# Rebalancing a grouped graph-attention layer across ScalarE, VectorE and GpSimd: value evacuation, early softmax of the second graph, and the high part of the MLP hidden layer

A Trainium2 kernel in raw Bass, reviewed for correctness before it was run.

## The reference

~~~python
import numpy as np
import jax
import jax.numpy as jnp
def _softmax(x, axis=-1):
    return jax.nn.softmax(x, axis=axis)
def _gelu(x):
    return jax.nn.gelu(x, approximate=True)
def _silu(x):
    return jax.nn.silu(x)
def _sigmoid(x):
    return jax.nn.sigmoid(x)
def _layernorm(x, axis=-1, eps=1e-05):
    m = jnp.mean(x, axis=axis, keepdims=True)
    v = jnp.var(x, axis=axis, keepdims=True)
    return (x - m) / jnp.sqrt(v + eps)
def _scatter_add(tgt, idx, src, axis=0):
    return tgt.at[idx].add(src)
def _segment_sum(src, seg, n):
    return jax.ops.segment_sum(src, seg, n)
kernel_name = 'mk_adj_seq_d1_adj_r2_b36a2c'
def setup_inputs(seed: int=0):
    np.random.seed(seed)
    _w = jnp.asarray
    def _rec_inputs():
        import jax
        import jax.numpy as jnp
        _gk = jax.random.key(seed)
        x = -0.0005207 + 1.001 * jax.random.normal(jax.random.fold_in(_gk, 1), (64, 128, 256), jnp.float32)
        _a = jax.random.bernoulli(jax.random.fold_in(_gk, 2), 0.0625, (64, 128, 128))
        adj = _a
        return (x, adj)
    x, adj = _rec_inputs()
    def _L0_gnn_setup():
        import jax, jax.numpy as jnp
        import numpy as np
        HIDDEN = 256
        HEADS = 8
        HEAD_DIM = HIDDEN // HEADS
        D_FF = 4 * HIDDEN
        NEG = -1000000000.0
        def _layernorm(x, g, b, eps=1e-05):
            mu = jnp.mean(x, axis=-1, keepdims=True)
            var = jnp.var(x, axis=-1, keepdims=True)
            return (x - mu) * jax.lax.rsqrt(var + eps) * g + b
        key = jax.random.key(seed)
        ks = jax.random.split(key, 16)
        B, S = (2, 1024)
        s = 1.0 / np.sqrt(HIDDEN)
        inp = {'x': jax.random.normal(ks[0], (B, S, HIDDEN), dtype=jnp.float32), 'adj_mask': jax.random.bernoulli(ks[1], 0.5, (B, S, S)), 'ln1_g': jnp.ones((HIDDEN,), jnp.float32), 'ln1_b': jnp.zeros((HIDDEN,), jnp.float32), 'ln2_g': jnp.ones((HIDDEN,), jnp.float32), 'ln2_b': jnp.zeros((HIDDEN,), jnp.float32), 'Wq': jax.random.uniform(ks[2], (HIDDEN, HIDDEN), jnp.float32, -s, s), 'bq': jnp.zeros((HIDDEN,), jnp.float32), 'Wk': jax.random.uniform(ks[3], (HIDDEN, HIDDEN), jnp.float32, -s, s), 'bk': jnp.zeros((HIDDEN,), jnp.float32), 'Wv': jax.random.uniform(ks[4], (HIDDEN, HIDDEN), jnp.float32, -s, s), 'bv': jnp.zeros((HIDDEN,), jnp.float32), 'Wo': jax.random.uniform(ks[5], (HIDDEN, HIDDEN), jnp.float32, -s, s), 'bo': jnp.zeros((HIDDEN,), jnp.float32), 'W1': jax.random.uniform(ks[6], (HIDDEN, D_FF), jnp.float32, -s, s), 'b1': jnp.zeros((D_FF,), jnp.float32), 'W2': jax.random.uniform(ks[7], (D_FF, HIDDEN), jnp.float32, -1.0 / np.sqrt(D_FF), 1.0 / np.sqrt(D_FF)), 'b2': jnp.zeros((HIDDEN,), jnp.float32)}
        return inp
    _L0_gnn_all = _L0_gnn_setup()
    _L0_gnn_in = {k: v for k, v in _L0_gnn_all.items() if k in ('ln1_g', 'ln1_b', 'ln2_g', 'ln2_b', 'Wq', 'bq', 'Wk', 'bk', 'Wv', 'bv', 'Wo', 'bo', 'W1', 'b1', 'W2', 'b2')}
    del _L0_gnn_all
    return {'x': x, 'adj': adj, 'L0_gnn_ln1_g': _L0_gnn_in['ln1_g'], 'L0_gnn_ln1_b': _L0_gnn_in['ln1_b'], 'L0_gnn_ln2_g': _L0_gnn_in['ln2_g'], 'L0_gnn_ln2_b': _L0_gnn_in['ln2_b'], 'L0_gnn_Wq': _L0_gnn_in['Wq'], 'L0_gnn_bq': _L0_gnn_in['bq'], 'L0_gnn_Wk': _L0_gnn_in['Wk'], 'L0_gnn_bk': _L0_gnn_in['bk'], 'L0_gnn_Wv': _L0_gnn_in['Wv'], 'L0_gnn_bv': _L0_gnn_in['bv'], 'L0_gnn_Wo': _L0_gnn_in['Wo'], 'L0_gnn_bo': _L0_gnn_in['bo'], 'L0_gnn_W1': _L0_gnn_in['W1'], 'L0_gnn_b1': _L0_gnn_in['b1'], 'L0_gnn_W2': _L0_gnn_in['W2'], 'L0_gnn_b2': _L0_gnn_in['b2']}
def reference(x, adj, L0_gnn_ln1_g, L0_gnn_ln1_b, L0_gnn_ln2_g, L0_gnn_ln2_b, L0_gnn_Wq, L0_gnn_bq, L0_gnn_Wk, L0_gnn_bk, L0_gnn_Wv, L0_gnn_bv, L0_gnn_Wo, L0_gnn_bo, L0_gnn_W1, L0_gnn_b1, L0_gnn_W2, L0_gnn_b2):
    import jax
    import jax.numpy as jnp
    def _L0_gnn_ref(x, adj_mask, ln1_g, ln1_b, ln2_g, ln2_b, Wq, bq, Wk, bk, Wv, bv, Wo, bo, W1, b1, W2, b2):
        import jax, jax.numpy as jnp
        import numpy as np
        HIDDEN = 256
        HEADS = 8
        HEAD_DIM = HIDDEN // HEADS
        D_FF = 4 * HIDDEN
        NEG = -1000000000.0
        def _layernorm(x, g, b, eps=1e-05):
            mu = jnp.mean(x, axis=-1, keepdims=True)
            var = jnp.var(x, axis=-1, keepdims=True)
            return (x - mu) * jax.lax.rsqrt(var + eps) * g + b
        B, S, H = x.shape
        nx = _layernorm(x, ln1_g, ln1_b)
        q = (nx @ Wq + bq).reshape(B, S, HEADS, HEAD_DIM)
        k = (nx @ Wk + bk).reshape(B, S, HEADS, HEAD_DIM)
        v = (nx @ Wv + bv).reshape(B, S, HEADS, HEAD_DIM)
        scores = jnp.einsum('bqhd,bkhd->bhqk', q, k) / np.sqrt(HEAD_DIM)
        scores = jnp.where(adj_mask[:, None, :, :], scores, NEG)
        attn = jax.nn.softmax(scores, axis=-1)
        out = jnp.einsum('bhqk,bkhd->bqhd', attn, v).reshape(B, S, H)
        out = out @ Wo + bo
        x = x + out
        nx = _layernorm(x, ln2_g, ln2_b)
        mlp = jax.nn.gelu(nx @ W1 + b1, approximate=False) @ W2 + b2
        return x + mlp
    x = _L0_gnn_ref(x, adj, L0_gnn_ln1_g, L0_gnn_ln1_b, L0_gnn_ln2_g, L0_gnn_ln2_b, L0_gnn_Wq, L0_gnn_bq, L0_gnn_Wk, L0_gnn_bk, L0_gnn_Wv, L0_gnn_bv, L0_gnn_Wo, L0_gnn_bo, L0_gnn_W1, L0_gnn_b1, L0_gnn_W2, L0_gnn_b2)
    return x
_drawn_inputs = setup_inputs
def setup_inputs(seed=0):
    import zlib
    import numpy as np
    out = dict(_drawn_inputs(seed))
    spreads = {'L0_gnn_ln1_g': (1.0, 0.547),
     'L0_gnn_ln1_b': (0.0, 0.1),
     'L0_gnn_ln2_g': (1.0, 0.2),
     'L0_gnn_ln2_b': (0.0, 0.382),
     'L0_gnn_bq': (0.0, 0.8),
     'L0_gnn_bk': (0.0, 0.8),
     'L0_gnn_bv': (0.0, 0.1),
     'L0_gnn_bo': (0.0, 0.1),
     'L0_gnn_b1': (0.0, 0.1),
     'L0_gnn_b2': (0.0, 0.1)}
    factors = {}
    for name, (base, spread) in spreads.items():
        noise = np.random.default_rng([zlib.crc32(name.encode()), seed]).standard_normal(out[name].shape)
        drawn = base * np.exp(spread * noise) if base else spread * noise
        out[name] = jnp.asarray(drawn.astype(out[name].dtype))
    for name, factor in factors.items():
        out[name] = (out[name] * factor).astype(out[name].dtype)
    return out
~~~

## The kernel before

This version passed the check below.

~~~python
from contextlib import ExitStack
import concourse.bass as bass
from concourse import mybir
F32 = mybir.dt.float32
F32R = mybir.dt.float32r
I32 = mybir.dt.int32
U8 = mybir.dt.uint8
ALU = mybir.AluOpType
ACT = mybir.ActivationFunctionType
P = 128
G = 4
HEADS = 8
EPS = 1e-5
MASKED = 1e30
RSQRT_GUESS = 1597463007.0
NEWTON = 3
RS_PARTS = 1 + NEWTON
RS_STEPS = 5 + 3 * NEWTON
BANK_COLS = 512
TA, TB, WA, WB = 4, 5, 6, 7
XT = 2
UP_BANKS = (WA, WB, TA, TB, 0, 1, 2, 3)
def wait(eng, sem, value):
    if isinstance(value, int) and value <= 0:
        return
    eng.wait_ge(sem, value)
def hold_for(eng, sem, value, passed):
    if isinstance(value, int):
        return wait(eng, sem, value)
    eng.wait_ge(sem, value)
    eng.sem_inc(passed, 1)
def graph_layer(nc, x, adj, ln1_g, ln1_b, ln2_g, ln2_b, Wq, bq, Wk, bk, Wv, bv, Wo, bo, W1, b1, W2, b2, out):
    B, S, H = x.shape
    FF = W1.shape[1]
    NG = B // G
    D = H // HEADS
    KC = H // P
    FC = FF // P
    R = P // D
    TOK = G * P
    SCALE = float(D) ** -0.5
    assert S == P and D == 32 and TOK == BANK_COLS and KC == 2
    with ExitStack() as ctx:
        def sb(name, shape, dt=F32):
            return ctx.enter_context(nc.sbuf_tensor(name, shape, dt))
        def sem(name):
            return ctx.enter_context(nc.semaphore(name))
        ps = ctx.enter_context(nc.psum_tensor("ps", [P, 8, BANK_COLS], F32))
        w_hi = sb("w_hi", [P, 4, KC, H], F32R)
        w_lo = sb("w_lo", [P, 4, KC, H], F32R)
        w1_hi = sb("w1_hi", [P, KC, FF], F32R)
        w1_lo = sb("w1_lo", [P, KC, FF], F32R)
        w2_hi = sb("w2_hi", [P, FC, H], F32R)
        w2_lo = sb("w2_lo", [P, FC, H], F32R)
        stage_a = sb("stage_a", [P, 4, KC, H])
        stage_b = sb("stage_b", [P, KC, FF])
        stage_c = sb("stage_c", [P, FC, H])
        g1c, b1c, g2c, b2c = (sb(n, [P, KC]) for n in ("g1c", "b1c", "g2c", "b2c"))
        bqkv = sb("bqkv", [P, 3, KC])
        bff = sb("bff", [P, FC])
        qkv_bias = sb("qkv_bias", [P, 3, KC])
        ff_bias = sb("ff_bias", [P, FC])
        v_bias_wide = sb("v_bias_wide", [P, KC, P])
        bo_row = sb("bo_row", [P, H])
        b2_row = sb("b2_row", [P, H])
        o_bias_row = sb("o_bias_row", [P, H])
        ident = sb("ident", [P, P])
        x_in = sb("x_in", [P, G, H])
        adj_in = sb("adj_in", [P, G, S], U8)
        mask = sb("mask", [P, G, S])
        x_res = sb("x_res", [P, G, H])
        x_hat = sb("x_hat", [P, G, H])
        xT_hi = sb("xT_hi", [P, KC, TOK], F32R)
        xT_lo = sb("xT_lo", [P, KC, TOK], F32R)
        qT = sb("qT", [P, KC, TOK])
        kT = sb("kT", [P, KC, TOK])
        v_sb = sb("v_sb", [P, G, H])
        masked = sb("masked", [P, 2, HEADS, S])
        row_max = sb("row_max", [P, 2, HEADS])
        neg_max = sb("neg_max", [P, 2, HEADS])
        prob = sb("prob", [P, 2, HEADS, S])
        row_sum = sb("row_sum", [P, 2, HEADS])
        inv_sum = sb("inv_sum", [P, 2, HEADS])
        prob_n = sb("prob_n", [P, 2, HEADS, S])
        pT = sb("pT", [P, HEADS, S])
        oT_hi = sb("oT_hi", [P, KC, P], F32R)
        oT_lo = sb("oT_lo", [P, KC, P], F32R)
        x2 = sb("x2", [P, G, H])
        x2_res = sb("x2_res", [P, G, H])
        x2_hat = sb("x2_hat", [P, G, H])
        x2T_hi = sb("x2T_hi", [P, KC, TOK], F32R)
        x2T_lo = sb("x2T_lo", [P, KC, TOK], F32R)
        h_f32 = sb("h_f32", [P, 2, TOK])
        h_hi = sb("h_hi", [P, FC, TOK], F32R)
        h_lo = sb("h_lo", [P, FC, TOK], F32R)
        y_out = sb("y_out", [P, G, H])
        st = [sb(f"st{n}", [P, G, 6]) for n in (1, 2)]
        mv = [sb(f"mv{n}", [P, G, 2]) for n in (1, 2)]
        neg_mu = [sb(f"neg_mu{n}", [P, G]) for n in (1, 2)]
        rstd = [sb(f"rstd{n}", [P, G]) for n in (1, 2)]
        rs_tmp = [[sb(f"rs_{t}{n}", [P, G]) for t in ("var_eps", "neg_half", "a")] for n in (1, 2)]
        half_bits = sb("half_bits", [P, G], I32)
        wa_in, wb_in, wc_in, vec_in = (sem(n) for n in ("wa_in", "wb_in", "wc_in", "vec_in"))
        x_loaded, adj_loaded, y_stored = (sem(n) for n in ("x_loaded", "adj_loaded", "y_stored"))
        ident_ready, bias_mm, bias_ready, wide_ready, orow_mm, orow_ready, w_ready, fold = (
            sem(n) for n in ("ident_ready", "bias_mm", "bias_ready", "wide_ready", "orow_mm", "orow_ready",
                             "w_ready", "fold"))
        ff_bias_ready = sem("ff_bias_ready")
        pe_xT, pe_qk, pe_v, pe_score, pe_pT, pe_pv, pe_wo, pe_x2T, pe_w1, pe_w2 = (
            sem(n) for n in ("pe_xT", "pe_qk", "pe_v", "pe_score", "pe_pT", "pe_pv", "pe_wo", "pe_x2T",
                             "pe_w1", "pe_w2"))
        xT_hi_ok, qk_ok, exp_ok, x2T_hi_ok, h_f32_ok, h_hi_ok, pT_a_ok, oT_hi_ok = (
            sem(n) for n in ("xT_hi_ok", "qk_ok", "exp_ok", "x2T_hi_ok", "h_f32_ok", "h_hi_ok", "pT_a_ok",
                             "oT_hi_ok"))
        xT_lo_ok, v_ok, max_ok, neg_max_ok, inv_ok, x2T_lo_ok, h_lo_ok, pT_b_ok, oT_lo_ok, x2_ok, y_ok = (
            sem(n) for n in ("xT_lo_ok", "v_ok", "max_ok", "neg_max_ok", "inv_ok", "x2T_lo_ok", "h_lo_ok",
                             "pT_b_ok", "oT_lo_ok", "x2_ok", "y_ok"))
        x2_hat_b_ok = sem("x2_hat_b_ok")
        stats_ok = [sem(f"stats{n}_ok") for n in (1, 2)]
        mv_ok = [sem(f"mv{n}_ok") for n in (1, 2)]
        rs_step = [sem(f"rs_step{n}") for n in (1, 2)]
        prob_n_ok, x_hat_ok, x_res_ok, x2_res_ok, x2_hat_a_ok, mask_ok = (
            sem(n) for n in ("prob_n_ok", "x_hat_ok", "x_res_ok", "x2_res_ok", "x2_hat_a_ok", "mask_ok"))
        pool_passed, dve_passed = sem("pool_passed"), sem("dve_passed")
        block = ctx.enter_context(nc.Block())
        @block.sync
        def _(sp):
            def load_group(i, first_graph):
                wait(sp, x_hat_ok, i * G)
                wait(sp, x_res_ok, i * G)
                wait(sp, mask_ok, i)
                sp.dma_start(x_in[:, :, :], x[bass.ds(first_graph, G)].rearrange("g p d -> p g d")).then_inc(x_loaded, 16)
                sp.dma_start(adj_in[:, :, :], adj[bass.ds(first_graph, G)].rearrange("g p d -> p g d")).then_inc(adj_loaded, 16)
            def store_group(m, first_graph):
                for j in range(G):
                    wait(sp, y_ok, 1 + m * G + (j + 1))
                    sp.dma_start(out[bass.ds(first_graph + j, 1)].rearrange("g p d -> p (g d)"),
                                 y_out[:, j, :]).then_inc(y_stored, 16)
            sp.sem_inc(y_stored, 1)
            sp.sem_inc(y_ok, 1)
            load_group(0, 0)
            for n, w in enumerate((Wq, Wk, Wv, Wo)):
                sp.dma_start(stage_a[:, n, :, :], w.rearrange("(c p) n -> p c n", p=P)).then_inc(wa_in, 16)
            sp.dma_start(stage_b[:, :, :], W1.rearrange("(c p) n -> p c n", p=P)).then_inc(wb_in, 16)
            sp.dma_start(stage_c[:, :, :], W2.rearrange("(c p) n -> p c n", p=P)).then_inc(wc_in, 16)
            load_group(1, G)
            with sp.Fori(1, NG - 1) as i:
                ahead = sp.snap(i * G + G)
                behind = [sp.snap(i * G - G + j) for j in range(G)]
                load_group(i + 1, ahead)
                for j in range(G):
                    sp.wait_ge(y_ok, 1 + i * G - G + (j + 1))
                    sp.dma_start(out[bass.ds(behind[j], 1)].rearrange("g p d -> p (g d)"),
                                 y_out[:, j, :]).then_inc(y_stored, 16)
            store_group(NG - 2, (NG - 2) * G)
            store_group(NG - 1, (NG - 1) * G)
            sp.wait_ge(y_stored, 1 + 16 * B)
        @block.tensor
        def _(pe):
            def split_mm(dst, pairs, before_lo=lambda: None):
                passes = [p for sh, sl, mh, ml in pairs for p in ((sh, mh), (sl, mh))]
                passes += [(sh, ml) for sh, sl, mh, ml in pairs]
                for n, (s, m) in enumerate(passes):
                    if n == 2 * len(pairs):
                        before_lo()
                    last = pe.matmul(dst, s, m, start=(n == 0), stop=(n == len(passes) - 1))
                return last
            def transpose_group(src, bank, done):
                for c in range(KC):
                    for j in range(G):
                        last = pe.transpose(ps[:, bank + c, j * P:(j + 1) * P], src[:, j, c * P:(c + 1) * P], ident[:, :])
                    last.then_inc(done, 1)
            def transpose_x(i):
                wait(pe, x_hat_ok, i * G + G)
                transpose_group(x_hat, XT, pe_xT)
            def q_k(i, products):
                for b in products:
                    n, c = divmod(b, KC)
                    cols = slice(c * P, (c + 1) * P)
                    if b == 0:
                        wait(pe, xT_hi_ok, i * KC + KC)
                        wait(pe, max_ok, i * G * KC)
                    split_mm(ps[:, b, :],
                             [(w_hi[:, n, k, cols], w_lo[:, n, k, cols], xT_hi[:, k, :], xT_lo[:, k, :])
                              for k in range(KC)], lambda: wait(pe, xT_lo_ok, i * KC + KC)).then_inc(pe_qk, 1)
            def values(i, graphs):
                for j in graphs:
                    if j == 0:
                        wait(pe, x2_ok, i * G)
                    if j == 1:
                        wait(pe, y_ok, 1 + i * G - G)
                    rows = slice(j * P, (j + 1) * P)
                    split_mm(ps[:, (WA, WB, TA, TB)[j], 0:H],
                             [(xT_hi[:, k, rows], xT_lo[:, k, rows], w_hi[:, 2, k, :], w_lo[:, 2, k, :])
                              for k in range(KC)]).then_inc(pe_v, 1)
            def scores(i, j):
                if j == 0:
                    wait(pe, qk_ok, i * 4 + 4)
                else:
                    wait(pe, max_ok, i * G * KC + j * KC)
                    if j == 2:
                        wait(pe, h_hi_ok, i * FC)
                rows = slice(j * P, (j + 1) * P)
                for c in range(KC):
                    for r in range(R):
                        part = slice(r * D, (r + 1) * D)
                        last = pe.matmul(ps[:, r, c * P:(c + 1) * P], qT[part, c, rows], kT[part, c, rows],
                                         start=True, stop=True)
                last.then_inc(pe_score, 1)
            def transpose_probs(i, j):
                if j == 0:
                    wait(pe, v_ok, i * G + G)
                    wait(pe, h_hi_ok, i * FC - 4)
                else:
                    wait(pe, oT_hi_ok, i * G + j)
                    wait(pe, oT_lo_ok, i * G + j)
                for c in range(KC):
                    wait(pe, prob_n_ok, i * G * KC + (j * KC + c + 1))
                    for r in range(R):
                        last = pe.transpose(ps[:, TA + c, r * P:(r + 1) * P], prob_n[:, j % 2, c * R + r, :], ident[:, :])
                    last.then_inc(pe_pT, 1)
            def attend(i, j):
                wait(pe, pT_a_ok, i * G + (j + 1))
                wait(pe, pT_b_ok, i * G + (j + 1))
                for c in range(KC):
                    for r in range(R):
                        h = c * R + r
                        last = pe.matmul(ps[r * D:(r + 1) * D, TA, c * P:(c + 1) * P], v_sb[:, j, h * D:(h + 1) * D],
                                         pT[:, h, :], start=True, stop=True)
                last.then_inc(pe_pv, 1)
            def project(i, j):
                wait(pe, oT_hi_ok, i * G + (j + 1))
                wait(pe, oT_lo_ok, i * G + (j + 1))
                wait(pe, x2_ok, i * G + j)
                split_mm(ps[:, WA, 0:H], [(oT_hi[:, k, :], oT_lo[:, k, :], w_hi[:, 3, k, :], w_lo[:, 3, k, :])
                                          for k in range(KC)]).then_inc(pe_wo, 1)
            def mlp_transpose(m, v_read):
                wait(pe, v_ok, v_read)
                wait(pe, x2_hat_a_ok, m * 2 + 2)
                wait(pe, x2_hat_b_ok, m * 2 + 2)
                transpose_group(x2_hat, TA, pe_x2T)
            def mlp_up(m, scores_read):
                wait(pe, x2T_hi_ok, m * KC + KC)
                for f in range(FC):
                    cols = slice(f * P, (f + 1) * P)
                    if f == 4:
                        wait(pe, max_ok, scores_read)
                    split_mm(ps[:, UP_BANKS[f], :],
                             [(w1_hi[:, k, cols], w1_lo[:, k, cols], x2T_hi[:, k, :], x2T_lo[:, k, :])
                              for k in range(KC)], lambda: wait(pe, x2T_lo_ok, m * KC + KC)).then_inc(pe_w1, 1)
            def mlp_down(m, j, half=None):
                rows = slice(j * P, (j + 1) * P)
                passes = [p for f in range(FC) for p in ((h_hi[:, f, rows], w2_hi[:, f, :]),
                                                         (h_hi[:, f, rows], w2_lo[:, f, :]),
                                                         (h_lo[:, f, rows], w2_hi[:, f, :]))]
                first, end = {None: (0, 3 * FC), 0: (0, 3 * FC // 2), 1: (3 * FC // 2, 3 * FC)}[half]
                if first == 0:
                    wait(pe, y_ok, 1 + m * G + j)
                    if j == 0:
                        wait(pe, h_hi_ok, m * FC + 2)
                for n in range(first, end):
                    if j == 0 and n % 3 == 0 and n > 3:
                        wait(pe, h_hi_ok, m * FC + (n // 3 + 1))
                    if j == 0 and n % 3 == 2:
                        wait(pe, h_lo_ok, m * FC + (n // 3 + 1))
                    last = pe.matmul(ps[:, WB, 0:H], *passes[n], start=(n == 0), stop=(n == 3 * FC - 1))
                if end == 3 * FC:
                    last.then_inc(pe_w2, 1)
            def body(i, with_mlp, with_next):
                m = i - 1
                q_k(i, (0,))
                if with_mlp:
                    project(m, G - 1)
                q_k(i, (1, 2, 3))
                values(i, (0, 1))
                scores(i, 0)
                values(i, (2, 3))
                if with_mlp:
                    mlp_transpose(m, i * G + G)
                scores(i, 1)
                if with_mlp:
                    mlp_up(m, i * G * KC + 2 * KC)
                for j in range(G):
                    last = j == G - 1
                    if with_mlp and last:
                        mlp_down(m, j, 0)
                    transpose_probs(i, j)
                    if j >= 1:
                        project(i, j - 1)
                    if with_next and last:
                        transpose_x(i + 1)
                    if with_mlp:
                        mlp_down(m, j, 1 if last else None)
                    attend(i, j)
                    if j + 2 < G:
                        scores(i, j + 2)
            pe.wait_ge(ident_ready, 2)
            transpose_x(0)
            pe.wait_ge(wa_in, 64)
            pe.wait_ge(vec_in, 16 * 10)
            for n in range(3):
                for c in range(KC):
                    for k in range(KC):
                        last = pe.matmul(ps[:, TA, n * KC + c:n * KC + c + 1], stage_a[:, n, k, c * P:(c + 1) * P],
                                         b1c[:, k:k + 1], start=(k == 0), stop=(k == KC - 1))
            last.then_inc(bias_mm, 1)
            pe.wait_ge(wide_ready, 1)
            for k in range(KC):
                last = pe.matmul(ps[:, TB, 0:H], v_bias_wide[:, k, :], stage_a[:, 3, k, :], start=(k == 0), stop=(k == KC - 1))
            last.then_inc(orow_mm, 1)
            pe.wait_ge(w_ready, 7)
            pe.wait_ge(orow_ready, 1)
            body(0, False, True)
            pe.wait_ge(w_ready, 11)
            for f in range(FC):
                for k in range(KC):
                    last = pe.matmul(ps[:, WB, f:f + 1], stage_b[:, k, f * P:(f + 1) * P], b2c[:, k:k + 1],
                                     start=(k == 0), stop=(k == KC - 1))
            last.then_inc(bias_mm, 1)
            pe.wait_ge(ff_bias_ready, 1)
            with pe.Fori(1, NG - 1) as i:
                body(i, True, True)
            body(NG - 1, True, False)
            project(NG - 1, G - 1)
            mlp_transpose(NG - 1, NG * G)
            pe.wait_ge(x2_ok, NG * G)
            pe.wait_ge(y_ok, 1 + (NG - 1) * G)
            mlp_up(NG - 1, NG * G * KC)
            for j in range(G):
                mlp_down(NG - 1, j)
        @block.scalar
        def _(act):
            def copy_T(i, hi, bank, mm_done, done):
                for c in range(KC):
                    wait(act, mm_done, i * KC + (c + 1))
                    act.copy(hi[:, c, :], ps[:, bank + c, :]).then_inc(done, 1)
            def q_k(i):
                for n, dst in enumerate((qT, kT)):
                    for c in range(KC):
                        wait(act, pe_qk, i * 4 + (n * KC + c + 1))
                        act.activation(dst[:, c, :], ps[:, n * KC + c, :], ACT.Identity, bias=qkv_bias[:, n, c:c + 1],
                                       scale=(SCALE, 1.0)[n]).then_inc(qk_ok, 1)
            def exps(i, j, chunks=range(KC)):
                for c in chunks:
                    wait(act, neg_max_ok, i * G * KC + (j * KC + c + 1))
                    for h in range(c * R, (c + 1) * R):
                        last = act.activation(prob[:, j % 2, h, :], masked[:, j % 2, h, :], ACT.Exp,
                                              bias=neg_max[:, j % 2, h:h + 1], accum_out=row_sum[:, j % 2, h:h + 1])
                    last.then_inc(exp_ok, 1)
            def probs_T(i, j):
                wait(act, pe_pT, i * G * KC + (j * KC + 1))
                act.copy(pT[:, 0:R, :], ps[:, TA, :].rearrange("p (h q) -> p h q", h=R)).then_inc(pT_a_ok, 1)
            def attn_hi(i, j):
                wait(act, pe_pv, i * G + (j + 1))
                act.copy(oT_hi[:, :, :], ps[:, TA, 0:KC * P].rearrange("p (c q) -> p c q", c=KC)).then_inc(oT_hi_ok, 1)
            def gelus(m):
                for f in range(FC):
                    wait(act, pe_w1, m * FC + (f + 1))
                    if f >= 2:
                        wait(act, h_lo_ok, m * FC + (f - 1))
                    act.activation(h_f32[:, f % 2, :], ps[:, UP_BANKS[f], :], ACT.Gelu,
                                   bias=ff_bias[:, f:f + 1]).then_inc(h_f32_ok, 1)
                    act.activation(h_hi[:, f, :], ps[:, UP_BANKS[f], :], ACT.Gelu,
                                   bias=ff_bias[:, f:f + 1]).then_inc(h_hi_ok, 1)
            def body(i, with_mlp, with_next):
                q_k(i)
                exps(i, 0, (0,))
                if with_mlp:
                    copy_T(i - 1, x2T_hi, TA, pe_x2T, x2T_hi_ok)
                exps(i, 0, (1,))
                if with_mlp:
                    gelus(i - 1)
                for j in range(G):
                    probs_T(i, j)
                    if j + 1 < G:
                        exps(i, j + 1)
                    elif with_next:
                        copy_T(i + 1, xT_hi, XT, pe_xT, xT_hi_ok)
                    attn_hi(i, j)
            for t, src in ((g1c[:, :], ln1_g), (b1c[:, :], ln1_b), (g2c[:, :], ln2_g), (b2c[:, :], ln2_b), (bqkv[:, 0, :], bq),
                           (bqkv[:, 1, :], bk), (bqkv[:, 2, :], bv), (bff[:, :], b1)):
                act.dma_start(t, src.rearrange("(c p) -> p c", p=P), allow_slow_non_contiguous=True).then_inc(vec_in, 16)
            act.dma_start(bo_row[:, :], bo.partition_broadcast(P)).then_inc(vec_in, 16)
            act.dma_start(b2_row[:, :], b2.partition_broadcast(P)).then_inc(vec_in, 16)
            copy_T(0, xT_hi, XT, pe_xT, xT_hi_ok)
            act.wait_ge(bias_ready, 2)
            body(0, False, True)
            act.wait_ge(ff_bias_ready, 1)
            with act.Fori(1, NG - 1) as i:
                body(i, True, True)
            body(NG - 1, True, False)
            copy_T(NG - 1, x2T_hi, TA, pe_x2T, x2T_hi_ok)
            gelus(NG - 1)
        @block.vector
        def _(dve):
            def stats(ln, i, j, src):
                dve.bn_stats(st[ln][:, j, :], src[:, j, :]).then_inc(stats_ok[ln], 1)
                hold_for(dve, stats_ok[ln], i * G + (j + 1), dve_passed)
                dve.bn_aggr(mv[ln][:, j, :], st[ln][:, j, :]).then_inc(mv_ok[ln], 1)
            def rsqrt_var(ln, i, part):
                step = [0 if part == 0 else 5 + 3 * (part - 1)]
                def link(ins):
                    step[0] += 1
                    ins.then_inc(rs_step[ln], 1)
                    wait(dve, rs_step[ln], i * RS_STEPS + step[0])
                y, (ve, nh, a) = rstd[ln], rs_tmp[ln]
                if part == 0:
                    wait(dve, mv_ok[ln], i * G + G)
                    dve.tensor_scalar(neg_mu[ln][:, :], mv[ln][:, :, 0], -1.0, None, ALU.mult).then_inc(rs_step[ln], 1)
                    step[0] += 1
                    link(dve.tensor_scalar(ve[:, :], mv[ln][:, :, 1], EPS, None, ALU.add))
                    link(dve.tensor_scalar(half_bits[:, :], ve[:, :].bitcast(I32), 1, None, ALU.logical_shift_right))
                    link(dve.tensor_scalar(y[:, :].bitcast(I32), half_bits[:, :], -1.0, RSQRT_GUESS, ALU.mult, ALU.add))
                    link(dve.tensor_scalar(nh[:, :], ve[:, :], -0.5, None, ALU.mult))
                else:
                    link(dve.tensor_tensor(a[:, :], y[:, :], y[:, :], ALU.mult))
                    link(dve.tensor_tensor(a[:, :], a[:, :], nh[:, :], ALU.mult))
                    link(dve.scalar_tensor_tensor(out=y[:, :], in0=a[:, :], scalar=1.5, in1=y[:, :],
                                                  op0=ALU.add, op1=ALU.mult))
            def lo_T(i, lo, hi, bank, hi_ok, done):
                for c in range(KC):
                    wait(dve, hi_ok, i * KC + (c + 1))
                    dve.tensor_tensor(lo[:, c, :], ps[:, bank + c, :], hi[:, c, :], ALU.subtract).then_inc(done, 1)
            def values(i, graphs):
                for j in graphs:
                    wait(dve, pe_v, i * G + (j + 1))
                    dve.tensor_copy(v_sb[:, j, :], ps[:, (WA, WB, TA, TB)[j], 0:H]).then_inc(v_ok, 1)
            def maxima(i, j):
                if j == 0:
                    wait(dve, mask_ok, i + 1)
                hold_for(dve, pe_score, i * G + (j + 1), dve_passed)
                for c in range(KC):
                    for r in range(R):
                        h = c * R + r
                        last = dve.tensor_tensor_reduce(masked[:, j % 2, h, :], ps[:, r, c * P:(c + 1) * P], mask[:, j, :],
                                                        1.0, -3.0e38, ALU.add, ALU.max, row_max[:, j % 2, h:h + 1])
                    last.then_inc(max_ok, 1)
                    wait(dve, max_ok, i * G * KC + (j * KC + c + 1))
                    dve.tensor_scalar(neg_max[:, j % 2, c * R:(c + 1) * R], row_max[:, j % 2, c * R:(c + 1) * R], -1.0, None,
                                      ALU.mult).then_inc(neg_max_ok, 1)
            def inverse(i, j, c):
                wait(dve, exp_ok, i * G * KC + (j * KC + c + 1))
                hs = slice(c * R, (c + 1) * R)
                dve.reciprocal(inv_sum[:, j % 2, hs], row_sum[:, j % 2, hs]).then_inc(inv_ok, 1)
            def probs_T(i, j):
                wait(dve, pe_pT, i * G * KC + (j * KC + KC))
                dve.tensor_copy(pT[:, R:2 * R, :], ps[:, TB, :].rearrange("p (h q) -> p h q", h=R)).then_inc(pT_b_ok, 1)
            def attn_lo(i, j):
                wait(dve, oT_hi_ok, i * G + (j + 1))
                dve.tensor_tensor(oT_lo[:, :, :], ps[:, TA, 0:KC * P].rearrange("p (c q) -> p c q", c=KC),
                                  oT_hi[:, :, :], ALU.subtract).then_inc(oT_lo_ok, 1)
            def residual(i, j):
                wait(dve, pe_wo, i * G + (j + 1))
                if j == 0:
                    wait(dve, x_res_ok, i * G + G)
                    wait(dve, x2_hat_a_ok, i * 2)
                    wait(dve, x2_res_ok, i * G)
                dve.tensor_tensor(x2[:, j, :], ps[:, WA, 0:H], x_res[:, j, :], ALU.add).then_inc(x2_ok, 1)
                wait(dve, x2_ok, i * G + (j + 1))
                stats(1, i, j, x2)
            def x2_hat_b(i):
                wait(dve, pe_x2T, i * KC)
                for j in (2, 3):
                    dve.tensor_scalar(x2_hat[:, j, :], x2[:, j, :], neg_mu[1][:, j:j + 1], rstd[1][:, j:j + 1],
                                      ALU.add, ALU.mult).then_inc(x2_hat_b_ok, 1)
            def gelu_lo(m, meanwhile=lambda f: None):
                for f in range(FC):
                    wait(dve, h_hi_ok, m * FC + (f + 1))
                    dve.tensor_tensor(h_lo[:, f, :], h_f32[:, f % 2, :], h_hi[:, f, :], ALU.subtract).then_inc(h_lo_ok, 1)
                    meanwhile(f)
            def finish(m, j):
                wait(dve, pe_w2, m * G + (j + 1))
                wait(dve, x2_res_ok, m * G + (j + 1))
                wait(dve, y_stored, 1 + m * G * 16)
                dve.tensor_tensor(y_out[:, j, :], ps[:, WB, 0:H], x2_res[:, j, :], ALU.add).then_inc(y_ok, 1)
            def ln1_stats(i, j):
                if j == 0:
                    wait(dve, x_loaded, (i + 1) * 16)
                    wait(dve, x_hat_ok, i * G)
                stats(0, i, j, x_in)
            def next_ln1(i, f):
                if f < RS_PARTS:
                    rsqrt_var(0, i + 1, f)
            def split_mlp_weights():
                dve.wait_ge(wb_in, 16)
                for k in range(KC):
                    dve.tensor_scalar(w1_hi[:, k, :], stage_b[:, k, :], g2c[:, k:k + 1], None, ALU.mult).then_inc(fold, 1)
                dve.wait_ge(wc_in, 16)
                for k in range(2):
                    half = slice(k * FC // 2, (k + 1) * FC // 2)
                    dve.tensor_copy(w2_hi[:, half, :], stage_c[:, half, :]).then_inc(fold, 1)
                dve.wait_ge(fold, 11)
                for k in range(KC):
                    dve.scalar_tensor_tensor(out=w1_lo[:, k, :], in0=stage_b[:, k, :], scalar=g2c[:, k:k + 1],
                                             in1=w1_hi[:, k, :], op0=ALU.mult, op1=ALU.subtract).then_inc(w_ready, 1)
                for k in range(2):
                    half = slice(k * FC // 2, (k + 1) * FC // 2)
                    dve.tensor_tensor(w2_lo[:, half, :], stage_c[:, half, :], w2_hi[:, half, :],
                                      ALU.subtract).then_inc(w_ready, 1)
            def body(i, with_mlp, with_next):
                m = i - 1
                if with_mlp:
                    residual(m, G - 1)
                    for part in range(RS_PARTS):
                        rsqrt_var(1, m, part)
                    x2_hat_b(m)
                values(i, (0, 1))
                maxima(i, 0)
                values(i, (2, 3))
                if with_mlp:
                    lo_T(m, x2T_lo, x2T_hi, TA, x2T_hi_ok, x2T_lo_ok)
                maxima(i, 1)
                for c in range(KC):
                    inverse(i, 0, c)
                if with_next:
                    for j in range(G):
                        ln1_stats(i + 1, j)
                meanwhile = (lambda f: next_ln1(i, f)) if with_next else (lambda f: None)
                if with_mlp:
                    gelu_lo(m, meanwhile)
                else:
                    for f in range(FC):
                        meanwhile(f)
                    split_mlp_weights()
                for j in range(G):
                    last = j == G - 1
                    probs_T(i, j)
                    if j >= 1:
                        residual(i, j - 1)
                    if last:
                        if with_next:
                            lo_T(i + 1, xT_lo, xT_hi, XT, xT_hi_ok, xT_lo_ok)
                        attn_lo(i, j)
                        if with_mlp:
                            finish(m, j)
                    else:
                        inverse(i, j + 1, 0)
                        if with_mlp:
                            finish(m, j)
                        inverse(i, j + 1, 1)
                        attn_lo(i, j)
                    if j + 2 < G:
                        maxima(i, j + 2)
            for j in range(G):
                ln1_stats(0, j)
            for part in range(RS_PARTS):
                rsqrt_var(0, 0, part)
            dve.wait_ge(wa_in, 64)
            dve.wait_ge(vec_in, 16 * 10)
            for n in range(3):
                for k in range(KC):
                    dve.tensor_scalar(w_hi[:, n, k, :], stage_a[:, n, k, :], g1c[:, k:k + 1], None, ALU.mult).then_inc(fold, 1)
            dve.tensor_copy(w_hi[:, 3, :, :], stage_a[:, 3, :, :]).then_inc(fold, 1)
            dve.wait_ge(fold, 7)
            for n in range(3):
                for k in range(KC):
                    dve.scalar_tensor_tensor(out=w_lo[:, n, k, :], in0=stage_a[:, n, k, :], scalar=g1c[:, k:k + 1],
                                             in1=w_hi[:, n, k, :], op0=ALU.mult, op1=ALU.subtract).then_inc(w_ready, 1)
            dve.tensor_tensor(w_lo[:, 3, :, :], stage_a[:, 3, :, :], w_hi[:, 3, :, :], ALU.subtract).then_inc(w_ready, 1)
            lo_T(0, xT_lo, xT_hi, XT, xT_hi_ok, xT_lo_ok)
            dve.wait_ge(bias_mm, 1)
            dve.tensor_tensor(qkv_bias[:, :, :], ps[:, TA, 0:3 * KC].rearrange("p (n c) -> p n c", n=3), bqkv[:, :, :],
                              ALU.add).then_inc(bias_ready, 1)
            dve.wait_ge(bias_ready, 1)
            dve.tensor_copy(v_bias_wide[:, :, :], qkv_bias[:, 2, :].unsqueeze(2).broadcast_to([P, KC, P])).then_inc(wide_ready, 1)
            dve.tensor_scalar(qkv_bias[:, 0, :], qkv_bias[:, 0, :], SCALE, None, ALU.mult).then_inc(bias_ready, 1)
            dve.wait_ge(orow_mm, 1)
            dve.tensor_tensor(o_bias_row[:, :], ps[:, TB, 0:H], bo_row[:, :], ALU.add).then_inc(orow_ready, 1)
            body(0, False, True)
            dve.wait_ge(bias_mm, 2)
            dve.tensor_tensor(ff_bias[:, :], ps[:, WB, 0:FC], bff[:, :], ALU.add).then_inc(ff_bias_ready, 1)
            with dve.Fori(1, NG - 1) as i:
                body(i, True, True)
            body(NG - 1, True, False)
            residual(NG - 1, G - 1)
            for part in range(RS_PARTS):
                rsqrt_var(1, NG - 1, part)
            x2_hat_b(NG - 1)
            lo_T(NG - 1, x2T_lo, x2T_hi, TA, x2T_hi_ok, x2T_lo_ok)
            gelu_lo(NG - 1)
            for j in range(G):
                finish(NG - 1, j)
        @block.gpsimd
        def _(pool):
            def hold(sem, value):
                hold_for(pool, sem, value, pool_passed)
            def make_mask(i):
                hold(adj_loaded, (i + 1) * 16)
                hold(max_ok, i * G * KC)
                nc.gpsimd.tensor_scalar(mask[:, :, :], adj_in[:, :, :], MASKED, -MASKED, ALU.mult, ALU.add).then_inc(mask_ok, 1)
            def apply_ln(ln, i, dst, src, graphs, done):
                hold(rs_step[ln], (i + 1) * RS_STEPS)
                for j in graphs:
                    nc.gpsimd.tensor_scalar(dst[:, j, :], src[:, j, :], neg_mu[ln][:, j:j + 1], rstd[ln][:, j:j + 1],
                                            ALU.add, ALU.mult).then_inc(done, 1)
            def ln1(i):
                hold(pe_xT, i * KC)
                apply_ln(0, i, x_hat, x_in, range(G), x_hat_ok)
            def add_o_bias(i, j):
                wait(pool, x2_ok, i * G + (j - G + 1))
                nc.gpsimd.tensor_tensor(x_res[:, j, :], x_in[:, j, :], o_bias_row[:, :], ALU.add).then_inc(x_res_ok, 1)
            def normalise(i, j):
                for c in range(KC):
                    wait(pool, inv_ok, i * G * KC + (j * KC + c + 1))
                    hs = slice(c * R, (c + 1) * R)
                    nc.gpsimd.tensor_tensor(prob_n[:, j % 2, hs, :], prob[:, j % 2, hs, :],
                                            inv_sum[:, j % 2, hs].unsqueeze(2).broadcast_to([P, R, S]), ALU.mult).then_inc(prob_n_ok, 1)
            def add_b2(i, j):
                wait(pool, x2_ok, i * G + (j + 1))
                wait(pool, y_ok, 1 + i * G + (j - G + 1))
                nc.gpsimd.tensor_tensor(x2_res[:, j, :], x2[:, j, :], b2_row[:, :], ALU.add).then_inc(x2_res_ok, 1)
            def body(i, with_next):
                normalise(i, 0)
                normalise(i, 1)
                if with_next:
                    ln1(i + 1)
                normalise(i, 2)
                add_b2(i, 0)
                if with_next:
                    add_o_bias(i + 1, 0)
                normalise(i, 3)
                if with_next:
                    make_mask(i + 1)
                for j in range(1, G):
                    add_b2(i, j)
                    if with_next:
                        add_o_bias(i + 1, j)
                hold(pe_x2T, i * KC)
                apply_ln(1, i, x2_hat, x2, (0, 1), x2_hat_a_ok)
            nc.gpsimd.memset(ident[:, :], 0.0).then_inc(ident_ready, 1)
            pool.wait_ge(ident_ready, 1)
            nc.gpsimd.affine_select(out=ident[:, :], in_=ident[:, :], compare_op=ALU.not_equal, fill=1.0, base=0,
                                    pattern=[[-1, P]], channel_multiplier=1).then_inc(ident_ready, 1)
            ln1(0)
            make_mask(0)
            pool.wait_ge(orow_ready, 1)
            for j in range(G):
                add_o_bias(0, j)
            body(0, True)
            with pool.Fori(1, NG - 1) as i:
                body(i, True)
            body(NG - 1, False)
_INS = ["x", "adj"] + ["L0_gnn_" + n for n in ("ln1_g", "ln1_b", "ln2_g", "ln2_b", "Wq", "bq", "Wk", "bk", "Wv", "bv",
                                               "Wo", "bo", "W1", "b1", "W2", "b2")]
def kernel(**inputs):
    import numpy as _np
    import concourse.bacc as _bacc
    from concourse import mybir as _mybir
    from concourse.bass_utils import run_bass_kernel_spmd as _run
    nc = _bacc.Bacc("TRN2", target_bir_lowering=False, num_devices=1)
    arrays, args = {}, []
    for name in _INS:
        a = _np.ascontiguousarray(inputs[name])
        arrays[f"in_{name}"] = a
        args.append(nc.dram_tensor(f"in_{name}", a.shape, _mybir.dt.from_np(a.dtype), kind="ExternalInput").ap())
    out = nc.dram_tensor("out_0", arrays["in_x"].shape, _mybir.dt.float32, kind="ExternalOutput").ap()
    graph_layer(nc, *args, out)
    r = _run(nc, [arrays], core_ids=[0])
    return r.results[0]["out_0"]
~~~

## The change

The change takes work off ScalarE and VectorE. GELU is now evaluated once per hidden chunk into a four-slot fp32 ring, and GpSimd makes the rounded high part with a copy instead of ScalarE evaluating GELU a second time. Value evacuation is split, with VectorE copying graphs 0 and 1 and ScalarE copying graphs 2 and 3. The exponentials and reciprocals of graph 1 move ahead of the MLP section, so both of the first two graphs can be normalised before GpSimd turns to the hidden layer.

~~~diff
--- before.py
+++ after.py
@@ -89,9 +89,9 @@
         x2_res = sb("x2_res", [P, G, H])
         x2_hat = sb("x2_hat", [P, G, H])
         x2T_hi = sb("x2T_hi", [P, KC, TOK], F32R)
         x2T_lo = sb("x2T_lo", [P, KC, TOK], F32R)
-        h_f32 = sb("h_f32", [P, 2, TOK])
+        h_f32 = sb("h_f32", [P, 4, TOK])
         h_hi = sb("h_hi", [P, FC, TOK], F32R)
         h_lo = sb("h_lo", [P, FC, TOK], F32R)
         y_out = sb("y_out", [P, G, H])
         st = [sb(f"st{n}", [P, G, 6]) for n in (1, 2)]
@@ -108,20 +108,20 @@
         ff_bias_ready = sem("ff_bias_ready")
         pe_xT, pe_qk, pe_v, pe_score, pe_pT, pe_pv, pe_wo, pe_x2T, pe_w1, pe_w2 = (
             sem(n) for n in ("pe_xT", "pe_qk", "pe_v", "pe_score", "pe_pT", "pe_pv", "pe_wo", "pe_x2T",
                              "pe_w1", "pe_w2"))
-        xT_hi_ok, qk_ok, exp_ok, x2T_hi_ok, h_f32_ok, h_hi_ok, pT_a_ok, oT_hi_ok = (
-            sem(n) for n in ("xT_hi_ok", "qk_ok", "exp_ok", "x2T_hi_ok", "h_f32_ok", "h_hi_ok", "pT_a_ok",
+        xT_hi_ok, qk_ok, v_b_ok, exp_ok, x2T_hi_ok, h_f32_ok, pT_a_ok, oT_hi_ok = (
+            sem(n) for n in ("xT_hi_ok", "qk_ok", "v_b_ok", "exp_ok", "x2T_hi_ok", "h_f32_ok", "pT_a_ok",
                              "oT_hi_ok"))
-        xT_lo_ok, v_ok, max_ok, neg_max_ok, inv_ok, x2T_lo_ok, h_lo_ok, pT_b_ok, oT_lo_ok, x2_ok, y_ok = (
-            sem(n) for n in ("xT_lo_ok", "v_ok", "max_ok", "neg_max_ok", "inv_ok", "x2T_lo_ok", "h_lo_ok",
+        xT_lo_ok, v_a_ok, max_ok, neg_max_ok, inv_ok, x2T_lo_ok, h_lo_ok, pT_b_ok, oT_lo_ok, x2_ok, y_ok = (
+            sem(n) for n in ("xT_lo_ok", "v_a_ok", "max_ok", "neg_max_ok", "inv_ok", "x2T_lo_ok", "h_lo_ok",
                              "pT_b_ok", "oT_lo_ok", "x2_ok", "y_ok"))
         x2_hat_b_ok = sem("x2_hat_b_ok")
         stats_ok = [sem(f"stats{n}_ok") for n in (1, 2)]
         mv_ok = [sem(f"mv{n}_ok") for n in (1, 2)]
         rs_step = [sem(f"rs_step{n}") for n in (1, 2)]
-        prob_n_ok, x_hat_ok, x_res_ok, x2_res_ok, x2_hat_a_ok, mask_ok = (
-            sem(n) for n in ("prob_n_ok", "x_hat_ok", "x_res_ok", "x2_res_ok", "x2_hat_a_ok", "mask_ok"))
+        prob_n_ok, x_hat_ok, x_res_ok, x2_res_ok, x2_hat_a_ok, mask_ok, h_hi_ok = (
+            sem(n) for n in ("prob_n_ok", "x_hat_ok", "x_res_ok", "x2_res_ok", "x2_hat_a_ok", "mask_ok", "h_hi_ok"))
         pool_passed, dve_passed = sem("pool_passed"), sem("dve_passed")
         block = ctx.enter_context(nc.Block())
         @block.sync
         def _(sp):
@@ -198,9 +198,9 @@
                     wait(pe, qk_ok, i * 4 + 4)
                 else:
                     wait(pe, max_ok, i * G * KC + j * KC)
                     if j == 2:
-                        wait(pe, h_hi_ok, i * FC)
+                        wait(pe, h_f32_ok, i * FC)
                 rows = slice(j * P, (j + 1) * P)
                 for c in range(KC):
                     for r in range(R):
                         part = slice(r * D, (r + 1) * D)
@@ -208,10 +208,11 @@
                                          start=True, stop=True)
                 last.then_inc(pe_score, 1)
             def transpose_probs(i, j):
                 if j == 0:
-                    wait(pe, v_ok, i * G + G)
-                    wait(pe, h_hi_ok, i * FC - 4)
+                    wait(pe, v_a_ok, i * 2 + 2)
+                    wait(pe, v_b_ok, i * 2 + 2)
+                    wait(pe, h_f32_ok, i * FC - 4)
                 else:
                     wait(pe, oT_hi_ok, i * G + j)
                     wait(pe, oT_lo_ok, i * G + j)
                 for c in range(KC):
@@ -234,9 +235,9 @@
                 wait(pe, x2_ok, i * G + j)
                 split_mm(ps[:, WA, 0:H], [(oT_hi[:, k, :], oT_lo[:, k, :], w_hi[:, 3, k, :], w_lo[:, 3, k, :])
                                           for k in range(KC)]).then_inc(pe_wo, 1)
             def mlp_transpose(m, v_read):
-                wait(pe, v_ok, v_read)
+                wait(pe, v_b_ok, v_read)
                 wait(pe, x2_hat_a_ok, m * 2 + 2)
                 wait(pe, x2_hat_b_ok, m * 2 + 2)
                 transpose_group(x2_hat, TA, pe_x2T)
             def mlp_up(m, scores_read):
@@ -256,11 +257,11 @@
                 first, end = {None: (0, 3 * FC), 0: (0, 3 * FC // 2), 1: (3 * FC // 2, 3 * FC)}[half]
                 if first == 0:
                     wait(pe, y_ok, 1 + m * G + j)
                     if j == 0:
-                        wait(pe, h_hi_ok, m * FC + 2)
+                        wait(pe, h_f32_ok, m * FC + 2)
                 for n in range(first, end):
-                    if j == 0 and n % 3 == 0 and n > 3:
+                    if j == 0 and n % 3 == 0:
                         wait(pe, h_hi_ok, m * FC + (n // 3 + 1))
                     if j == 0 and n % 3 == 2:
                         wait(pe, h_lo_ok, m * FC + (n // 3 + 1))
                     last = pe.matmul(ps[:, WB, 0:H], *passes[n], start=(n == 0), stop=(n == 3 * FC - 1))
@@ -275,9 +276,9 @@
                 values(i, (0, 1))
                 scores(i, 0)
                 values(i, (2, 3))
                 if with_mlp:
-                    mlp_transpose(m, i * G + G)
+                    mlp_transpose(m, i * 2 + 2)
                 scores(i, 1)
                 if with_mlp:
                     mlp_up(m, i * G * KC + 2 * KC)
                 for j in range(G):
@@ -321,9 +322,9 @@
             with pe.Fori(1, NG - 1) as i:
                 body(i, True, True)
             body(NG - 1, True, False)
             project(NG - 1, G - 1)
-            mlp_transpose(NG - 1, NG * G)
+            mlp_transpose(NG - 1, NG * 2)
             pe.wait_ge(x2_ok, NG * G)
             pe.wait_ge(y_ok, 1 + (NG - 1) * G)
             mlp_up(NG - 1, NG * G * KC)
             for j in range(G):
@@ -339,8 +340,12 @@
                     for c in range(KC):
                         wait(act, pe_qk, i * 4 + (n * KC + c + 1))
                         act.activation(dst[:, c, :], ps[:, n * KC + c, :], ACT.Identity, bias=qkv_bias[:, n, c:c + 1],
                                        scale=(SCALE, 1.0)[n]).then_inc(qk_ok, 1)
+            def values(i):
+                for j in (2, 3):
+                    wait(act, pe_v, i * G + (j + 1))
+                    act.copy(v_sb[:, j, :], ps[:, (WA, WB, TA, TB)[j], 0:H]).then_inc(v_b_ok, 1)
             def exps(i, j, chunks=range(KC)):
                 for c in chunks:
                     wait(act, neg_max_ok, i * G * KC + (j * KC + c + 1))
                     for h in range(c * R, (c + 1) * R):
@@ -355,27 +360,26 @@
                 act.copy(oT_hi[:, :, :], ps[:, TA, 0:KC * P].rearrange("p (c q) -> p c q", c=KC)).then_inc(oT_hi_ok, 1)
             def gelus(m):
                 for f in range(FC):
                     wait(act, pe_w1, m * FC + (f + 1))
-                    if f >= 2:
-                        wait(act, h_lo_ok, m * FC + (f - 1))
-                    act.activation(h_f32[:, f % 2, :], ps[:, UP_BANKS[f], :], ACT.Gelu,
+                    if f >= 4:
+                        wait(act, h_lo_ok, m * FC + (f - 3))
+                    act.activation(h_f32[:, f % 4, :], ps[:, UP_BANKS[f], :], ACT.Gelu,
                                    bias=ff_bias[:, f:f + 1]).then_inc(h_f32_ok, 1)
-                    act.activation(h_hi[:, f, :], ps[:, UP_BANKS[f], :], ACT.Gelu,
-                                   bias=ff_bias[:, f:f + 1]).then_inc(h_hi_ok, 1)
             def body(i, with_mlp, with_next):
                 q_k(i)
-                exps(i, 0, (0,))
+                values(i)
                 if with_mlp:
                     copy_T(i - 1, x2T_hi, TA, pe_x2T, x2T_hi_ok)
-                exps(i, 0, (1,))
+                exps(i, 0)
+                exps(i, 1)
                 if with_mlp:
                     gelus(i - 1)
                 for j in range(G):
                     probs_T(i, j)
-                    if j + 1 < G:
+                    if 1 <= j < G - 1:
                         exps(i, j + 1)
-                    elif with_next:
+                    if j == G - 1 and with_next:
                         copy_T(i + 1, xT_hi, XT, pe_xT, xT_hi_ok)
                     attn_hi(i, j)
             for t, src in ((g1c[:, :], ln1_g), (b1c[:, :], ln1_b), (g2c[:, :], ln2_g), (b2c[:, :], ln2_b), (bqkv[:, 0, :], bq),
                            (bqkv[:, 1, :], bk), (bqkv[:, 2, :], bv), (bff[:, :], b1)):
@@ -420,12 +424,12 @@
             def lo_T(i, lo, hi, bank, hi_ok, done):
                 for c in range(KC):
                     wait(dve, hi_ok, i * KC + (c + 1))
                     dve.tensor_tensor(lo[:, c, :], ps[:, bank + c, :], hi[:, c, :], ALU.subtract).then_inc(done, 1)
-            def values(i, graphs):
-                for j in graphs:
+            def values(i):
+                for j in (0, 1):
                     wait(dve, pe_v, i * G + (j + 1))
-                    dve.tensor_copy(v_sb[:, j, :], ps[:, (WA, WB, TA, TB)[j], 0:H]).then_inc(v_ok, 1)
+                    dve.tensor_copy(v_sb[:, j, :], ps[:, (WA, WB, TA, TB)[j], 0:H]).then_inc(v_a_ok, 1)
             def maxima(i, j):
                 if j == 0:
                     wait(dve, mask_ok, i + 1)
                 hold_for(dve, pe_score, i * G + (j + 1), dve_passed)
@@ -465,9 +469,9 @@
                                       ALU.add, ALU.mult).then_inc(x2_hat_b_ok, 1)
             def gelu_lo(m, meanwhile=lambda f: None):
                 for f in range(FC):
                     wait(dve, h_hi_ok, m * FC + (f + 1))
-                    dve.tensor_tensor(h_lo[:, f, :], h_f32[:, f % 2, :], h_hi[:, f, :], ALU.subtract).then_inc(h_lo_ok, 1)
+                    dve.tensor_tensor(h_lo[:, f, :], h_f32[:, f % 4, :], h_hi[:, f, :], ALU.subtract).then_inc(h_lo_ok, 1)
                     meanwhile(f)
             def finish(m, j):
                 wait(dve, pe_w2, m * G + (j + 1))
                 wait(dve, x2_res_ok, m * G + (j + 1))
@@ -503,19 +507,20 @@
                     residual(m, G - 1)
                     for part in range(RS_PARTS):
                         rsqrt_var(1, m, part)
                     x2_hat_b(m)
-                values(i, (0, 1))
+                values(i)
                 maxima(i, 0)
-                values(i, (2, 3))
                 if with_mlp:
                     lo_T(m, x2T_lo, x2T_hi, TA, x2T_hi_ok, x2T_lo_ok)
                 maxima(i, 1)
                 for c in range(KC):
                     inverse(i, 0, c)
                 if with_next:
                     for j in range(G):
                         ln1_stats(i + 1, j)
+                for c in range(KC):
+                    inverse(i, 1, c)
                 meanwhile = (lambda f: next_ln1(i, f)) if with_next else (lambda f: None)
                 if with_mlp:
                     gelu_lo(m, meanwhile)
                 else:
@@ -533,12 +538,14 @@
                         attn_lo(i, j)
                         if with_mlp:
                             finish(m, j)
                     else:
-                        inverse(i, j + 1, 0)
+                        if j >= 1:
+                            inverse(i, j + 1, 0)
                         if with_mlp:
                             finish(m, j)
-                        inverse(i, j + 1, 1)
+                        if j >= 1:
+                            inverse(i, j + 1, 1)
                         attn_lo(i, j)
                     if j + 2 < G:
                         maxima(i, j + 2)
             for j in range(G):
@@ -608,11 +615,17 @@
             def add_b2(i, j):
                 wait(pool, x2_ok, i * G + (j + 1))
                 wait(pool, y_ok, 1 + i * G + (j - G + 1))
                 nc.gpsimd.tensor_tensor(x2_res[:, j, :], x2[:, j, :], b2_row[:, :], ALU.add).then_inc(x2_res_ok, 1)
-            def body(i, with_next):
+            def hidden_hi(m):
+                for f in range(FC):
+                    hold(h_f32_ok, m * FC + (f + 1))
+                    nc.gpsimd.tensor_copy(h_hi[:, f, :], h_f32[:, f % 4, :]).then_inc(h_hi_ok, 1)
+            def body(i, with_mlp, with_next):
                 normalise(i, 0)
                 normalise(i, 1)
+                if with_mlp:
+                    hidden_hi(i - 1)
                 if with_next:
                     ln1(i + 1)
                 normalise(i, 2)
                 add_b2(i, 0)
@@ -635,12 +648,13 @@
             make_mask(0)
             pool.wait_ge(orow_ready, 1)
             for j in range(G):
                 add_o_bias(0, j)
-            body(0, True)
+            body(0, False, True)
             with pool.Fori(1, NG - 1) as i:
-                body(i, True)
-            body(NG - 1, False)
+                body(i, True, True)
+            body(NG - 1, True, False)
+            hidden_hi(NG - 1)
 _INS = ["x", "adj"] + ["L0_gnn_" + n for n in ("ln1_g", "ln1_b", "ln2_g", "ln2_b", "Wq", "bq", "Wk", "bk", "Wv", "bv",
                                                "Wo", "bo", "W1", "b1", "W2", "b2")]
 def kernel(**inputs):
     import numpy as _np
~~~

## The check

The check is the build for the chip, then a run in the instruction-level simulator with its race detector on. The run must end, and the outputs must be finite and agree with the reference within bounds. The ways it can end:

A. it passes
B. a data race: two accesses to the same memory (SBUF, PSUM or DRAM) that nothing orders, a PSUM bank conflict among them
C. a semaphore race: a wait that different increments can meet, or an increment or clear that is not ordered with a wait and can change what the wait sees
D. deadlock or hang: instructions wait on each other for ever, whether the build finds the cycle, the simulator stops, or the run times out
E. NaN or inf turns up in an output or on the way
F. wrong values: finite, but they differ from the reference by more than the check allows
G. a read of memory that was never written or still holds another tile's data, or an access out of bounds
H. the build refuses the kernel: no space, an operand or instruction that the hardware rules do not allow, or a check of the builder such as low-precision accumulation
I. the chip stops the program with an error

## The review, before the run

Constants: G=4, KC=2, FC=8, NG=16, m=i-1.

**h_f32 ring.**
- ScalarE writes slot `f % 4`. GpSimd reads it after `hold(h_f32_ok, m * FC + (f + 1))`. VectorE reads it after `h_hi_ok`, which follows the GpSimd copy, so ScalarE's write is ordered before it transitively.
- Reuse at f>=4 waits `h_lo_ok, m * FC + (f - 3)`. For f=4 that is m*8+1, VectorE's subtract of f=0, which itself followed GpSimd's read. Both readers are covered.
- Across groups, f<4 waits `pe_w1`. `mlp_up(m)` comes after `mlp_down(m-1)`, which waited all eight `h_lo_ok`. Safe.

**h_hi and h_lo.** Their last old reader is `mlp_down(m-1)`. New writes follow the chain `pe_w1` → `h_f32_ok` → `h_hi_ok`. `mlp_down` now waits `h_hi_ok` at every `n % 3 == 0`, f=0 and f=1 included.

**PSUM after the semaphore swap.**
- `transpose_probs(i,0)` waits `h_f32_ok, i * FC - 4` = m*8+4, so WA, WB, TA and TB have been read.
- `scores(i,2)` waits i*8, so banks 0–3 have been read.
- `mlp_down` waits m*8+2 for WB.
- One GELU read per bank now exists, so counting `h_f32_ok` is correct.

**Value banks, the least trusted place.**
- `mlp_transpose` now waits only `v_b_ok`, i*2+2, which covers TA and TB.
- No `v_a_ok` wait stands before `mlp_up` rewrites WA and WB. However, `scores(i,1)` first waits `max_ok` at i*8+2, and VectorE issues `values(i)` before `maxima(i,0)`.
- The old kernel already relied on in-order completion of this kind, with one increment on the last of four reductions. In body 0, `transpose_probs` waits both semaphores.
- `v_sb[2..3]` is rewritten only after `pe_v`, which follows `attend(i-1,3)`.

**Early exps(i,1).**
- `prob[:,1]`, `row_sum[:,1]`, `inv_sum[:,1]` and `prob_n[:,1]` were last used for (i-1,3). ScalarE has passed `attn_hi(i-1,3)`, which follows `pe_pv`, the transposes, `prob_n_ok` and `inv_ok`.
- `masked[:,1]` is rewritten by `maxima(i,3)` after `inverse(i,1,·)` waited `exp_ok`.
- Exps, inverses and normalises still run once each, in the order 0, 1, 2, 3.

**Deadlock.**
- GpSimd blocks in `hidden_hi(m)` after `normalise(i,1)`. It needs GELUs, which need `mlp_up`, `maxima(i,1)`, `exps(i,1)` and `gelu_lo`. None needs GpSimd work placed later in body i.
- `ln1_stats(i+1)` needs a load gated on GpSimd's body i-1.
- `gelu_lo` f=0..3 finishes the rsqrt steps that `ln1(i+1)` holds on, and `ln1` follows `hidden_hi`.
- ScalarE's values (2,3) follow its `q_k`, which releases `scores(i,0)`.
- In the tail, GpSimd applies the second layernorm and then runs `hidden_hi(NG-1)`. Totals agree: `v_b_ok` NG*2, `h_hi_ok` NG*8.

**Semaphores.** Each new or moved one has a single incrementing engine and a monotone count. The GpSimd copy uses `hold`, the existing carrier for loop-valued waits. The tuple unpackings match in length.

**Space.** SBUF per partition:

| Item | Bytes |
|---|---|
| Weights and staging | 73,728 |
| Eight G×H buffers | 32,768 |
| Six transposed buffers | 24,576 |
| Softmax buffers with pT | 28,672 |
| h_hi and h_lo | 32,768 |
| h_f32 | 8,192 |
| The rest | about 10,050 |

The total is about 210,750 bytes. The Trainium skill's SBUF page gives 224 KiB less 16 KiB of descriptor scratch, which is 212,992. It fits with roughly 2 KB spare, tight but enough for modest padding of the small tensors.

**Dtypes and numerics.** GpSimd touches only SBUF here. Its fp32 to float32r copy replaces a float32r activation output, and `h_lo` is still taken against the stored `h_hi`, so the split stays consistent. ScalarE's value copy stays fp32.

Chances: A 86%, B 4%, C 1%, D 2%, E 1%, F 2%, G 1%, H 3%, I 0%.

Forecast: A

## The result

The version passed the check.

## An earlier try

An earlier version of this change failed with a data race:

~~~text
RaceCondition: Single-core race (core 0)
READ(h_hi) without proper synchronization with prior op WRITE(h_hi) which is Pool instruction #44, but this READ is only synchronized with Pool instructions through #41.
Prior Instruction I-2855 :  PL TensorCopy wait:S[h_f32_ok]>=R[Pool_tmp_2852] out=[dt.float32r@h_hi_set:[[4096, 128], [1, 512]]] in=[dt.float32@h_f32_set:[[2048, 128], [1, 512]]]  update:S[h_hi_ok]++1
Current Instruction I-617 :  PE Matmult wait:S[h_f32_ok]>=R[PE_tmp_614] out=[dt.float32@ps_set+3584:[[4096, 128], [1, 256]]] in=[dt.float32r@w2_hi_set:[[2048, 128], [1, 256]], dt.float32r@h_hi_set:[[4096, 128], [1, 128]]] start_tensor_calc=True stop_tensor_calc=False tile_size=(128, 128) tile_position=(0, 0) 
~~~

From that version to this one:

~~~diff
--- before.py
+++ after.py
@@ -260,7 +260,7 @@
                     if j == 0:
                         wait(pe, h_f32_ok, m * FC + 2)
                 for n in range(first, end):
-                    if j == 0 and n % 3 == 0 and n > 3:
+                    if j == 0 and n % 3 == 0:
                         wait(pe, h_hi_ok, m * FC + (n // 3 + 1))
                     if j == 0 and n % 3 == 2:
                         wait(pe, h_lo_ok, m * FC + (n // 3 + 1))
@@ -618,7 +618,7 @@
                 nc.gpsimd.tensor_tensor(x2_res[:, j, :], x2[:, j, :], b2_row[:, :], ALU.add).then_inc(x2_res_ok, 1)
             def hidden_hi(m):
                 for f in range(FC):
-                    wait(pool, h_f32_ok, m * FC + (f + 1))
+                    hold(h_f32_ok, m * FC + (f + 1))
                     nc.gpsimd.tensor_copy(h_hi[:, f, :], h_f32[:, f % 4, :]).then_inc(h_hi_ok, 1)
             def body(i, with_mlp, with_next):
                 normalise(i, 0)
~~~

## Which parts matter

Each of these was run through the same check:

- the change without its part at lines 343 to 377 (from `def exps(i, j, chunks=range(KC)):`) of the kernel before: deadlocked ("DeadlockException: Deadlock detected! / simulate(): machine quiescent with 31 timeline(s) still parked — deadlock: /   core 0 I-1540: parked on SemWait { wait: SyncWait { sync_type: semaphore, id: 120, ant_name: Some("pe_pT"), wait_mode: sem_ge_imm, wait_value: Some(1), wait_reg: None }, receive_overhead_ns: 8 }")

## Why

**High part of the hidden layer.** This is the place that an earlier try decides. GpSimd now writes `h_hi`, while the counter that frees the PSUM banks, `h_f32_ok`, belongs to ScalarE. The old entry wait `h_hi_ok, m * FC + 2` did two jobs: it showed that bank WB had been read, and that the first two `h_hi` chunks were ready.

The earlier try turned that wait into `h_f32_ok` and kept `n % 3 == 0 and n > 3`. The first `h_hi_ok` wait was then at n=6, so n=0 and n=3 read chunks 0 and 1 with no GpSimd ordering of their own.

The report shows the n=0 case. The Matmult has `start_tensor_calc=True`, reads `h_hi_set` at offset 0 and waits only on `S[h_f32_ok]`. The racing write is `PL TensorCopy` into the same offset.

With `if j == 0 and n % 3 == 0:` every chunk is waited for before its first pass. Graphs j=1 to 3 follow on the same engine.

**Handing over values 2 and 3.** `v_b_ok` is incremented only in ScalarE's new `values`. The run without lines 343 to 377 shows the coupling.
- ScalarE in body 0 runs `q_k` and `exps(0, 0)`, then waits in `probs_T(0, 0)` for `pe_pT` 1. That is the value in the report; VectorE's first `pe_pT` wait is for 2.
- The TensorEngine in body 0 is at the head of `transpose_probs(0, 0)`, at `wait(pe, v_b_ok, i * 2 + 2)`, before any transpose that could raise `pe_pT`.
- No code left in that run raises `v_b_ok`. The report names the ScalarE wait; the TensorEngine's wait is read from the code.

**Values 0 and 1.** In the bodies that run `mlp_up`, no `v_a_ok` wait for that body's values precedes its writes of WA and WB. The order comes from `wait(pe, max_ok, i * G * KC + j * KC)` in `scores(i, 1)`, because VectorE issues `values(i)` before `maxima(i, 0)`. Moving `values` after `maxima(i, 1)` would remove that cover (not run).

**Ring of four.** `wait(act, h_lo_ok, m * FC + (f - 3))` makes f=4 wait for the subtract of f=0, which itself followed GpSimd's copy of f=0. Across groups, `mlp_down(m-1, 0)` waited for all eight `h_lo_ok` before `mlp_up(m)` could raise `pe_w1`. Using `f - 4` would leave the last reader of every reused slot unordered (not run).

**Early softmax of graph 1.** VectorE now runs `inverse(i, 1, c)` before `gelu_lo`, so ScalarE must run `exps(i, 1)` before `gelus`; it does. In the reverse order, ScalarE in `gelus` at f=4 would wait for `h_lo_ok`, while VectorE, earlier in its own order at `inverse(i, 1, 0)`, would wait for an `exp_ok` that ScalarE has not reached (not run). GpSimd's `normalise(i, 1)` before `hidden_hi` depends on the same placement.

**PSUM counts.** `i * FC - 4` covers WA, WB, TA and TB; `i * FC` covers banks 0 to 3. One GELU per bank makes `h_f32_ok` the right counter.

**Not settled.** The race report covers only the missing `h_hi_ok` waits. The same step also turned `wait(pool, h_f32_ok, …)` into `hold(…)`, and no run isolates that edit. The run with a part left out removed several edits at once and stopped in body 0, so it says nothing of the ring or the early exponentials on their own.

## On a chip

The pass does not show that a GpSimd copy from fp32 to float32r rounds on silicon as the simulator does, nor how far the chip's GELU lies from the simulated one; nothing shown settles either. The Trainium skill's SBUF page also says that a VectorE instruction with two SBUF inputs contends with a GpSimd instruction that reads SBUF, as `gelu_lo` and `hidden_hi` may, so the gain in time is open too.

## The review in hindsight

The forecast was right. The deciding step was "`mlp_down` now waits `h_hi_ok` at every `n % 3 == 0`, f=0 and f=1 included". Those are the two waits whose absence left the earlier try open, and the race there fell on the f=0 read.

The review also separated the two jobs of the old counter. It checked `h_f32_ok` against the PSUM banks and `h_hi_ok` against the data, instead of treating the swap as a rename. It found the indirect cover for WA and WB through `max_ok` with a count, and traced the early exponentials against VectorE's order.

One thin spot is the sentence that GpSimd uses `hold`, "the existing carrier for loop-valued waits". GpSimd's loop-valued waits use both forms, `hold` in `make_mask` and plain `wait` in `normalise` and `add_b2`, so the sentence does not show that `hold` is needed in `hidden_hi`, and no run isolates that edit either.

## What to carry to other kernels

When the producer of a buffer moves to another engine, list every wait on its old semaphore and ask of each whether it meant "data ready", "bank free" or both; for a wait that meant both, check that each order is still covered. Check the first chunks of a loop by number, since an entry wait may have covered them and let the loop's own condition skip them. When a copy moves to another engine under a new semaphore, confirm that the increment and the waits move together, since a wait whose increment is missing may never be met.
